# A change to a kernel

A Trainium2 kernel in Tile for eight cores. Each change is traced through the code before it is run; then its result is given, and at the end why.

## The inputs

From the reference program:

~~~python
kernel_name = 'mk_seq_postln_d1_jaxref_r8_6560d0'
~~~

The reference program's inputs, by name, type and shape, before any split over the cores:

~~~text
L0_attn_x: bfloat16 [8, 1024, 128]
L0_attn_in_proj_w: bfloat16 [128, 772]
L0_attn_conv_w: bfloat16 [4, 512]
L0_attn_conv_b: bfloat16 [512]
L0_attn_norm_w: bfloat16 [256]
L0_attn_out_proj_w: bfloat16 [256, 128]
L0_attn_dt_bias: bfloat16 [4]
L0_attn_A_log: bfloat16 [4]
L0_attn_D: bfloat16 [4]
L0_ffn_router_w: bfloat16 [128, 14]
L0_ffn_rms_w: bfloat16 [14, 128]
L0_ffn_w1: bfloat16 [14, 128, 256]
L0_ffn_w2: bfloat16 [14, 256, 128]
L0_ffn_rms_w_s: bfloat16 [2, 128]
L0_ffn_w1_s: bfloat16 [2, 128, 256]
L0_ffn_w2_s: bfloat16 [2, 256, 128]
~~~

## The kernel

This version passes the check below.

~~~python
from concourse import mybir
import concourse.bass as bass
from concourse.libnrt import PhysicalAddress, get_dma_mask_from_physical, logical_to_physical_core_id
F32 = mybir.dt.float32
BF = mybir.dt.bfloat16
ALU = mybir.AluOpType
ACTF = mybir.ActivationFunctionType
AX = mybir.AxisListType
RMS_EPS = 1.1920929e-07
LN_EPS = 1e-05
MIX_EPS = 1e-05
GATE_EPS = 1e-09
def input_shard_spec():
    return {"L0_attn_x": (("core_a", "core_b", "hbm"), None, None)}
AHEAD = 40.0
class Plan:
    BANKS = {"h1": (0, 1, 2), "y": (3,), "mm": (4, 5, 6, 7), "pj": (0, 1, 2, 4, 5, 6, 7)}
    COLD = 6.0
    def __init__(self):
        self.ops = []
        self.writer = {}
        self.readers = {}
    def op(self, eng, cost=None, fn=None, r=(), w=(), done=0.0, bias=0.0, ps=(), tag=None):
        i = len(self.ops)
        deps = set()
        for k in r:
            if k in self.writer:
                deps.add(self.writer[k])
        for k in w:
            if k in self.writer:
                deps.add(self.writer[k])
            deps |= self.readers.get(k, set())
        deps.discard(i)
        for k in r:
            self.readers.setdefault(k, set()).add(i)
        for k in w:
            self.writer[k] = i
            self.readers[k] = set()
        alts = {eng: (cost, fn)} if isinstance(eng, str) else dict(eng)
        alts = {e: (*v, 0.0)[:3] for e, v in alts.items()}
        self.ops.append(dict(i=i, alts=alts, deps=deps, done=done,
                             weight=min(v[0] for v in alts.values()) + bias, tag=tag,
                             ps=[k for k in (*r, *w, *ps) if isinstance(k, Bank)]))
    def order(self):
        ops = self.ops
        users = [[] for _ in ops]
        left = [len(o["deps"]) for o in ops]
        for o in ops:
            for d in o["deps"]:
                users[d].append(o["i"])
        for o in reversed(ops):
            o["prio"] = -o["weight"] - o["done"] + min((ops[u]["prio"] - 0.1 for u in users[o["i"]]), default=0.0)
        uses = {}
        for o in ops:
            for b in set(o["ps"]):
                uses[b] = uses.get(b, 0) + 1
        ready = {}
        avail = [0.0] * len(ops)
        for o in ops:
            if not left[o["i"]]:
                for e in o["alts"]:
                    ready.setdefault(e, set()).add(o["i"])
        free = {}
        bank_free = {k: 0.0 for k in range(8)}
        out = []
        while len(out) < len(ops):
            best = None
            for eng, rs in ready.items():
                t0 = free.get(eng, 0.0)
                cand = []
                for i in rs:
                    t = max(t0, avail[i] + ops[i]["alts"][eng][2])
                    opens = [b for b in set(ops[i]["ps"]) if b.bank is None]
                    if opens:
                        ks = [k for k in self.BANKS[opens[0].cls] if bank_free[k] is not None]
                        if not ks:
                            continue
                        t = max(t, min(bank_free[k] for k in ks))
                    cand.append((t, ops[i]["prio"], i))
                if not cand:
                    continue
                t = min(c[0] for c in cand)
                pick = min(c for c in ((p, i, s) for s, p, i in cand) if c[2] <= t + 1e-9)
                key = (pick[2], pick[0], pick[1])
                if best is None or key < best[0]:
                    best = (key, eng, pick[1])
            assert best is not None, "no operation can start"
            (t, _, _), eng, i = best
            o = ops[i]
            for b in set(o["ps"]):
                if b.bank is None:
                    b.bank = min((k for k in self.BANKS[b.cls] if bank_free[k] is not None), key=lambda k: bank_free[k])
                    bank_free[b.bank] = None
            cost, o["fn"], _ = o["alts"][eng]
            if eng == "PE" and t < self.COLD:
                cost *= 1.6
            end = t + cost
            free[eng] = end
            o.update(eng=eng, t=t, end=end)
            for e in o["alts"]:
                ready[e].discard(i)
            out.append(o)
            for b in set(o["ps"]):
                uses[b] -= 1
                if not uses[b]:
                    bank_free[b.bank] = end + 0.12
            for u in users[i]:
                same = eng in ops[u]["alts"]
                lat = o["done"] + (0.0 if same and eng == "PE" else 0.06 if same else 0.12)
                avail[u] = max(avail[u], end + lat)
                left[u] -= 1
                if not left[u]:
                    for e in ops[u]["alts"]:
                        ready.setdefault(e, set()).add(u)
        return out
class Bank:
    def __init__(self, cls, shape, dtype=F32):
        self.cls, self.shape, self.dtype, self.bank, self.tiles = cls, shape, dtype, None, None
    def __getitem__(self, idx):
        t = self.tiles[self.bank]
        n = 1
        for s in self.shape[1:]:
            n *= s
        if self.dtype == F32:
            ap = t[0:self.shape[0], 0:n]
        else:
            ap = t[0:self.shape[0], 0:n // 2].bitcast(self.dtype)
        if len(self.shape) > 2:
            names = "abcd"[:len(self.shape) - 1]
            ap = ap.rearrange(f"p ({' '.join(names)}) -> p {' '.join(names)}",
                              **{k: s for k, s in zip(names, self.shape[1:])})
        return ap[idx]
def send_to_rank0(tc, cc, sem, land, src):
    for arm in tc.SwitchCoreId([mybir.EngineType.Pool], n=256):
        node = arm.node_id_4
        base = arm.logical - arm.logical % 8
        phys = [logical_to_physical_core_id(base + r, node) for r in range(8)]
        masks = [get_dma_mask_from_physical(p, phys[0]) for p in phys]
        rank = arm.logical % 8
        pa = PhysicalAddress.from_phys(phys[0], node_id=node)
        cc.remote_dma(land[:, rank], src, remote_sem=sem, pid=pa.pnc, routing_id=pa.rid, dma_engine_mask=masks[rank])
        if rank == 0:
            cc.wait_inc(sem, sum(bin(m).count("1") for m in masks), acquire=[land])
def kernel(tc, ins, outs):
    nc = tc.nc
    V, S, P, T = nc.vector, nc.scalar, nc.gpsimd, nc.tensor
    out = outs[0]
    x_in = ins["L0_attn_x"]
    pl = Plan()
    op = pl.op
    import contextlib
    es = contextlib.ExitStack()
    with es:
        cst = es.enter_context(tc.sbuf_pool(name="cst", bufs=1))
        psp = es.enter_context(tc.psum_pool(name="psp", bufs=1))
        drm = es.enter_context(tc.tile_pool(name="drm", bufs=1, space=bass.MemoryType.DRAM))
        banks = [psp.tile([128, 512], F32, name=f"bank{i}") for i in range(8)]
        def bank(cls, shape, dtype=F32):
            b = Bank(cls, shape, dtype)
            b.tiles = banks
            return b
        def tl(shape, dtype, name):
            return cst.tile(shape, dtype, name=name)
        x_sb = tl([128, 4, 2, 128], BF, "x_sb")
        xv = x_in[0, :, :].rearrange("(q p c) d -> p q c d", q=4, c=2)
        w_in = tl([128, 772], BF, "w_in")
        cw = tl([128, 4, 512], BF, "cw")
        wc = tl([128, 4, 512], BF, "wc")
        bc = [tl([128, 4], BF, f"bc{i}") for i in range(3)]
        veca = tl([6, 128], BF, "veca")
        vecb = tl([16, 128], BF, "vecb")
        va_ = tl([128, 6], F32, "va_")
        vb_ = tl([128, 16], F32, "vb_")
        cbx = tl([128, 256], BF, "cbx")
        wo = tl([128, 2, 128], BF, "wo")
        won = tl([128, 2, 128], BF, "won")
        wr = tl([128, 14], BF, "wr")
        w1 = tl([128, 16, 256], BF, "w1")
        w1r = tl([128, 16, 256], BF, "w1r")
        w2 = tl([128, 16, 2, 128], BF, "w2")
        ones = tl([128, 128], BF, "ones")
        ident = tl([128, 128], BF, "ident")
        idD = tl([128, 4, 128], BF, "idD")
        tri = tl([128, 128], BF, "tri")
        low = tl([128, 128], BF, "low")
        mhalf = tl([128, 8], F32, "mhalf")
        xT = tl([128, 3 + 1024], BF, "xT")
        every = [tl([128, 8, 2, 128], BF, f"every{q}") for q in range(4)]
        gscr = drm.tile([4, 14, 256], BF, name="gscr")
        DMA = 1.6
        def copy(n, dst, src, r, w, pen=0.3):
            op({"ACT": (0.1 + n * 0.00085, lambda: S.copy(dst(), src())),
                "DVE": (0.07 + n * 0.00104, lambda: V.tensor_copy(dst(), src()), pen)}, r=r, w=w)
        def load(eng, dst, src, key, us, cost=0.4):
            e = {"SP": nc.sync, "ACT": nc.scalar, "POOL": nc.gpsimd}[eng]
            op(eng, cost, lambda: e.dma_start(out=dst, in_=src), w=[key], done=DMA + us)
        load("SP", x_sb[:, 0:2], xv[:, 0:2], "x0", 0.4)
        load("ACT", x_sb[:, 2:4], xv[:, 2:4], "x1", 0.4)
        load("SP", w_in[:], ins["L0_attn_in_proj_w"][:, :], "w_in", 0.8)
        load("POOL", bc[0][:], ins["L0_attn_dt_bias"][:].partition_broadcast(128), "bc0", 0.7, 0.55)
        load("POOL", bc[1][:], ins["L0_attn_A_log"][:].partition_broadcast(128), "bc1", 0.7, 0.55)
        op("POOL", 0.1, lambda: P.memset(ones[:], 1.0), w=["ones"])
        op("POOL", 0.2, lambda: P.affine_select(out=ident[:], in_=ones[:], pattern=[[-1, 128]],
                                                compare_op=ALU.is_equal, fill=0.0, base=0, channel_multiplier=1),
           r=["ones"], w=["ident"])
        cwv = ins["L0_attn_conv_w"][:, :]
        load("ACT", cw[:, :, 256:512], cwv[:, 256:512].partition_broadcast(128), "cwb", 1.6)
        op("ACT", 1.3, lambda: S.preload_act_table_set("natural_log_exp_and_others"), w=["table"])
        load("SP", veca[2:6], ins["L0_attn_conv_b"][:].rearrange("(a b) -> a b", b=128), "veca1", 1.5)
        load("SP", veca[0:2], ins["L0_attn_norm_w"][:].rearrange("(a b) -> a b", b=128), "veca0", 0.5)
        op("DVE", 0.1, lambda: V.memset(xT[:, 0:3], 0.0), w=["xTz"])
        op("DVE", 0.1, lambda: V.memset(cbx[:], 0.0), w=["cbx"])
        load("SP", cw[:, :, 0:256], cwv[:, 0:256].partition_broadcast(128), "cwx", 2.4)
        load("SP", cbx[0:1], ins["L0_attn_conv_b"][0:256].unsqueeze(0), "cbx", 1.0)
        op("POOL", 0.2, lambda: P.affine_select(out=tri[:], in_=ones[:], pattern=[[1, 128]], compare_op=ALU.is_ge,
                                                fill=0.0, base=0, channel_multiplier=-1), r=["ones"], w=["tri"])
        op("POOL", 0.2, lambda: P.affine_select(out=low[:], in_=ones[:], pattern=[[-1, 128]], compare_op=ALU.is_gt,
                                                fill=0.0, base=0, channel_multiplier=1), r=["ones"], w=["low"])
        op("POOL", 0.05, lambda: P.memset(mhalf[:], -0.5), w=["mhalf"])
        load("POOL", bc[2][:], ins["L0_attn_D"][:].partition_broadcast(128), "bc2", 0.3, 0.55)
        load("POOL", vecb[0:14], ins["L0_ffn_rms_w"][:, :], "vecb0", 0.5, 0.55)
        load("POOL", vecb[14:16], ins["L0_ffn_rms_w_s"][:, :], "vecb1", 0.5, 0.55)
        load("SP", wo[:], ins["L0_attn_out_proj_w"][:, :].rearrange("(k p) f -> p k f", k=2), "wo", 0.4)
        load("SP", wr[:], ins["L0_ffn_router_w"][:, :], "wr", 0.3)
        load("SP", w1[:, 14:16], ins["L0_ffn_w1_s"][:, :, :].rearrange("e d h -> d e h"), "w1s", 0.4)
        load("SP", w1[:, 0:14], ins["L0_ffn_w1"][:, :, :].rearrange("e d h -> d e h"), "w1", 2.8)
        load("SP", w2[:, 14:16], ins["L0_ffn_w2_s"][:, :, :].rearrange("e (p k) d -> p e k d", k=2), "w2s", 3.2)
        load("SP", w2[:, 0:14], ins["L0_ffn_w2"][:, :, :].rearrange("e (p k) d -> p e k d", k=2), "w2", 6.0)
        for q in range(4):
            for k in range(0, 8, 2):
                op("POOL", 0.47, lambda q=q, k=k: P.memset(every[q][:, k:k + 2], 0.0),
                   w=[("every", q, k)], tag="memset")
        for h in range(2):
            pt = bank("mm", [128, 2, 2, 128], BF)
            def tr(h=h, pt=pt):
                for q in range(2):
                    for c in range(2):
                        T.transpose(pt[:, q, c], x_sb[:, 2 * h + q, c], ident[:])
            op("PE", 0.45, tr, r=[f"x{h}", "ident"], w=[pt])
            for q in range(2):
                def cp(h=h, q=q, pt=pt):
                    return (xT[:, 3 + 512 * h + 256 * q:259 + 512 * h + 256 * q].rearrange("d (p c) -> d c p", c=2),
                            pt[:, q])
                op({"DVE": (0.34, lambda cp=cp: V.tensor_copy(*cp())), "ACT": (0.3, lambda cp=cp: S.copy(*cp()))},
                   r=[pt], w=[f"xT{2 * h + q}"])
        s3 = [128, 8, 4]
        h3 = [128, 4, 4]
        u, au, eu, lu, dt = (tl(s3, F32, n) for n in ("u", "au", "eu", "lu", "dt"))
        a = tl(s3, BF, "a")
        nA = tl([128, 4], F32, "nA")
        op("ACT", 0.1, lambda: S.activation(nA[:], bc[1][:], ACTF.Exp), r=["bc1", "table"], w=["nA"])
        def softplus(h):
            dps = bank("mm", h3)
            hs = slice(4 * h, 4 * h + 4)
            def f():
                for c in range(4):
                    cg = 4 * h + c
                    T.matmul(dps[:, c], lhsT=xT[:, 3 + 128 * cg:131 + 128 * cg], rhs=w_in[:, 768:772], start=True,
                             stop=True)
            op("PE", 0.1, f, r=[f"xT{2 * h}", f"xT{2 * h + 1}", "w_in"], w=[dps])
            op("DVE", 0.1, lambda: V.tensor_tensor(u[:, hs], dps[:], bc[0][:].unsqueeze(1).to_broadcast(h3), ALU.add),
               r=[dps, "bc0"], w=[("u", h)])
            op("DVE", 0.1, lambda: V.scalar_tensor_tensor(au[:, hs], u[:, hs], -1.0, u[:, hs], ALU.mult, ALU.min),
               r=[("u", h)], w=[("au", h)])
            op("ACT", 0.12, lambda: S.activation(eu[:, hs], au[:, hs], ACTF.Exp), r=[("au", h), "table"], w=[("eu", h)])
            op("ACT", 0.12, lambda: S.activation(lu[:, hs], eu[:, hs], ACTF.Ln, bias=1.0), r=[("eu", h)], w=[("lu", h)])
            op("DVE", 0.1, lambda: V.scalar_tensor_tensor(dt[:, hs], u[:, hs], 0.0, lu[:, hs], ALU.max, ALU.add),
               r=[("u", h), ("lu", h)], w=[("dt", h)])
            op("DVE", 0.1, lambda: V.scalar_tensor_tensor(a[:, hs], dt[:, hs], -1.0,
                                                          nA[:].unsqueeze(1).to_broadcast(h3), ALU.mult, ALU.mult),
               r=[("dt", h), "nA"], w=[("a", h)])
        softplus(0)
        softplus(1)
        E = [tl([128, 4, 128], BF, f"E{c}") for c in range(8)]
        ecd = tl([128, 2, 8, 4], F32, "ecd")
        def decay(c):
            aV = tl([128, 4, 128], BF, f"aV{c}")
            def f(e):
                e.tensor_tensor(aV[:], tri[:].unsqueeze(1).to_broadcast([128, 4, 128]),
                                a[:, c].unsqueeze(2).to_broadcast([128, 4, 128]), ALU.mult)
            op({"DVE": (0.62, lambda: f(V)), "POOL": (1.1, lambda: f(P))},
               r=["tri", ("a", c // 4)], w=[("aV", c)])
            d = bank("mm", [128, 4, 128])
            op("PE", 0.3, lambda: T.matmul(d[:], lhsT=low[:], rhs=aV[:], start=True, stop=True), r=["low", ("aV", c)],
               w=[d])
            op("ACT", 0.5, lambda: S.activation(E[c][:], d[:], ACTF.Exp), r=[d, "table"], w=[("E", c)])
        def wconv(lo, key):
            op("DVE", 0.65, lambda: V.tensor_tensor(
                wc[:, :, lo:lo + 256], w_in[:, 256 + lo:512 + lo].unsqueeze(1).to_broadcast([128, 4, 256]),
                cw[:, :, lo:lo + 256], ALU.mult), r=["w_in", key], w=[f"wc{lo}"])
        wconv(256, "cwb")
        for c in range(8):
            decay(c)
        cps = bank("mm", [128, 2, 8, 4])
        def f():
            T.matmul(cps[:, 0], lhsT=tri[:], rhs=a[:], start=True, stop=True)
            T.matmul(cps[:, 1], lhsT=ones[:], rhs=a[:], start=True, stop=True)
        op("PE", 0.1, f, r=["tri", "ones", ("a", 0), ("a", 1)], w=[cps])
        op("ACT", 0.12, lambda: S.activation(ecd[:], cps[:], ACTF.Exp), r=[cps, "table"], w=["ecd"])
        wconv(0, "cwx")
        op("ACT", 1.3, lambda: S.preload_act_table_set("silu_and_others"), w=["table"])
        vps = bank("mm", [128, 32], BF)
        op("PE", 0.1, lambda: T.transpose(vps[:, 0:6], veca[:], ident[0:6, 0:6]), r=["veca0", "veca1", "ident"], w=[vps])
        op("DVE", 0.1, lambda: V.tensor_copy(va_[:], vps[:, 0:6]), r=[vps], w=["va_"])
        def f():
            for k in range(2):
                V.tensor_scalar(won[:, k], wo[:, k], va_[:, k:k + 1], None, ALU.mult)
        op("DVE", 0.35, f, r=["wo", "va_"], w=["won"])
        vpb = bank("mm", [128, 16], BF)
        op("PE", 0.1, lambda: T.transpose(vpb[:], vecb[:], ident[0:16, 0:16]), r=["vecb0", "vecb1", "ident"], w=[vpb])
        op("DVE", 0.1, lambda: V.tensor_copy(vb_[:], vpb[:]), r=[vpb], w=["vb_"])
        op("POOL", 1.15, lambda: P.tensor_tensor(
            idD[:], ident[:].unsqueeze(1).to_broadcast([128, 4, 128]),
            bc[2][:].unsqueeze(2).to_broadcast([128, 4, 128]), ALU.mult), r=["ident", "bc2"], w=["idD"])
        for n, e in enumerate((14, 15, *range(14))):
            op({"POOL": (0.46, lambda e=e: P.tensor_scalar(w1r[:, e], w1[:, e], vb_[:, e:e + 1], 1.0, ALU.mult, ALU.mult)),
                "DVE": (0.2, lambda e=e: V.tensor_scalar(w1r[:, e], w1[:, e], vb_[:, e:e + 1], None, ALU.mult), 4.0)},
               r=["w1" if e < 14 else "w1s", "vb_"], w=[("w1r", e)])
        state = {"prev": None}
        Q = {}
        def project(q):
            t0 = 3 + 256 * q
            xk = ["xTz" if q == 0 else f"xT{q - 1}", f"xT{q}"]
            BC = tl([128, 2, 256], BF, f"BC{q}")
            ps = bank("pj", [128, 2, 256])
            for fc in range(2):
                for j0 in (0, 2):
                    def f(fc=fc, j0=j0):
                        for j in (j0, j0 + 1):
                            T.matmul(ps[:, fc], lhsT=wc[:, j, 256 + 128 * fc:384 + 128 * fc],
                                     rhs=xT[:, t0 - j:t0 - j + 256], start=(j == 0), stop=(j == 3))
                    op("PE", 0.27, f, r=[*xk, "wc256"], w=[ps])
            for fc in range(2):
                op("ACT", 0.38, lambda fc=fc: S.activation(BC[:, fc], ps[:, fc], ACTF.Silu, bias=va_[:, 4 + fc:5 + fc]),
                   r=[ps, "va_", "table"], w=[("BC", q, fc)])
            BT, CT = BC[:, 0], BC[:, 1]
            xs = tl([128, 2, 256], BF, f"xs{q}")
            px = bank("pj", [128, 2, 256])
            def f():
                T.matmul(px[:], lhsT=ones[:], rhs=cbx[:].unsqueeze(1).to_broadcast([128, 2, 256]), start=True, stop=False)
            op("PE", 0.28, f, r=["cbx", "ones"], w=[px])
            for i in range(2):
                for j0 in (0, 2):
                    def f(i=i, j0=j0):
                        ts = t0 + 128 * i
                        for j in (j0, j0 + 1):
                            T.matmul(px[:, i], lhsT=xT[:, ts - j:ts - j + 128], rhs=wc[:, j, 0:256], start=False,
                                     stop=(i == 1 and j == 3))
                    op("PE", 0.27, f, r=[*xk, "wc0"], w=[px])
            op("ACT", 0.5, lambda: S.activation(xs[:], px[:], ACTF.Silu), r=[px, "table"], w=[("xs", q)])
            bps = bank("mm", [128, 2, 128], BF)
            def f():
                for c in range(2):
                    T.transpose(bps[:, c], BT[:, 128 * c:128 * (c + 1)], ident[:])
            op("PE", 0.16, f, r=[("BC", q, 0), "ident"], w=[bps])
            Btm = tl([128, 2, 128], BF, f"Btm{q}")
            copy(256, lambda: Btm[:], lambda: bps[:], r=[bps], w=[("Btm", q)])
            gps = bank("mm", [128, 2, 128])
            def f():
                for c in range(2):
                    sl = slice(128 * c, 128 * (c + 1))
                    T.matmul(gps[:, c], lhsT=BT[:, sl], rhs=CT[:, sl], start=True, stop=True)
            op("PE", 0.16, f, r=[("BC", q, 0), ("BC", q, 1)], w=[gps])
            Gm = tl([128, 2, 128], BF, f"Gm{q}")
            op("DVE", 0.34, lambda: V.tensor_tensor(Gm[:], gps[:], tri[:].unsqueeze(1).to_broadcast([128, 2, 128]),
                                                    ALU.mult), r=[gps, "tri"], w=[("Gm", q)])
            zs = tl([128, 2, 256], BF, f"zs{q}")
            pz = bank("pj", [128, 2, 256])
            def f():
                for i in range(2):
                    T.matmul(pz[:, i], lhsT=xT[:, t0 + 128 * i:t0 + 128 * i + 128], rhs=w_in[:, 0:256], start=True,
                             stop=True)
            op("PE", 0.28, f, r=[*xk[1:], "w_in"], w=[pz])
            op("ACT", 0.5, lambda: S.activation(zs[:], pz[:], ACTF.Silu), r=[pz, "table"], w=[("zs", q)])
            Q[q] = CT, xs, Btm, Gm, zs
        def mamba(q):
            CT, xs, Btm, Gm, zs = Q[q]
            gT = tl([128, 2, 256], BF, f"gT{q}")
            h4 = [128, 4, 64]
            for c in range(2):
                cg = 2 * q + c
                x4 = xs[:, c].rearrange("p (h f) -> p h f", h=4)
                sl = slice(128 * c, 128 * (c + 1))
                M = tl([128, 4, 128], BF, f"M{cg}")
                op("DVE", 0.34, lambda c=c, cg=cg, M=M: V.tensor_tensor(
                    M[:], E[cg][:], Gm[:, c].unsqueeze(1).to_broadcast([128, 4, 128]), ALU.mult),
                   r=[("E", cg), ("Gm", q)], w=[("M", cg)])
                xdt = tl(h4, BF, f"xdt{cg}")
                op({"POOL": (0.58, lambda x4=x4, cg=cg, xdt=xdt: P.tensor_tensor(
                    xdt[:], x4, dt[:, cg].unsqueeze(2).to_broadcast(h4), ALU.mult)),
                    "DVE": (0.34, lambda x4=x4, cg=cg, xdt=xdt: V.tensor_tensor(
                    xdt[:], x4, dt[:, cg].unsqueeze(2).to_broadcast(h4), ALU.mult))},
                   r=[("xs", q), ("dt", q // 2)], w=[("xdt", cg)])
                prev = state["prev"]
                pk = ("S", cg - 1)
                if cg < 7:
                    xw = tl(h4, BF, f"xw{cg}")
                    op({"POOL": (0.58, lambda cg=cg, xdt=xdt, xw=xw: P.tensor_tensor(
                        xw[:], xdt[:], E[cg][:, :, 127:128].to_broadcast(h4), ALU.mult)),
                    "DVE": (0.34, lambda cg=cg, xdt=xdt, xw=xw: V.tensor_tensor(
                        xw[:], xdt[:], E[cg][:, :, 127:128].to_broadcast(h4), ALU.mult))},
                       r=[("xdt", cg), ("E", cg)], w=[("xw", cg)])
                    wps = bank("mm", h4)
                    if prev is not None:
                        Sd = tl(h4, BF, f"Sd{cg}")
                        op({"POOL": (0.58, lambda cg=cg, Sd=Sd, prev=prev: P.tensor_tensor(
                            Sd[:], prev[:], ecd[:, 1, cg].unsqueeze(2).to_broadcast(h4), ALU.mult)),
                    "DVE": (0.34, lambda cg=cg, Sd=Sd, prev=prev: V.tensor_tensor(
                            Sd[:], prev[:], ecd[:, 1, cg].unsqueeze(2).to_broadcast(h4), ALU.mult))},
                           r=[pk, "ecd"], w=[("Sd", cg)])
                        op("PE", 0.14, lambda wps=wps, Sd=Sd: T.matmul(wps[:], lhsT=ident[:], rhs=Sd[:], start=True,
                                                                      stop=False), r=[("Sd", cg), "ident"], w=[wps])
                    op("PE", 0.14, lambda wps=wps, xw=xw, c=c, prev=prev: T.matmul(
                        wps[:], lhsT=Btm[:, c], rhs=xw[:], start=(prev is None), stop=True),
                       r=[("Btm", q), ("xw", cg)], w=[wps])
                    nxt = tl(h4, BF, f"S{cg}")
                    copy(256, lambda nxt=nxt: nxt[:], lambda wps=wps: wps[:], r=[wps], w=[("S", cg)])
                    state["prev"] = nxt
                Y = bank("mm", [128, 2, 256])
                if prev is not None:
                    op("PE", 0.14, lambda Y=Y, sl=sl, prev=prev: T.matmul(Y[:, 1], lhsT=CT[:, sl], rhs=prev[:], start=True,
                                                                          stop=True), r=[("BC", q, 1), pk], w=[Y])
                def f(Y=Y, c=c, M=M, xdt=xdt, prev=prev):
                    for hd in range(4):
                        o = Y[:, 0, 64 * hd:64 * hd + 64]
                        T.matmul(o, lhsT=idD[:, hd], rhs=xs[:, c, 64 * hd:64 * hd + 64], start=(hd == 0), stop=False)
                        T.matmul(o, lhsT=M[:, hd], rhs=xdt[:, hd], start=False, stop=(prev is None and hd == 3))
                op("PE", 0.3, f, r=["idD", ("xs", q), ("M", cg), ("xdt", cg)], w=[Y])
                if prev is not None:
                    t1 = tl(h4, BF, f"t1{cg}")
                    op("DVE", 0.34, lambda Y=Y, t1=t1, cg=cg: V.tensor_tensor(
                        t1[:], Y[:, 1].rearrange("p (h f) -> p h f", h=4),
                        ecd[:, 0, cg].unsqueeze(2).to_broadcast(h4), ALU.mult), r=[Y, "ecd"], w=[("t1", cg)])
                    op("PE", 0.14, lambda Y=Y, t1=t1: T.matmul(Y[:, 0], lhsT=ident[:], rhs=t1[:], start=False, stop=True),
                       r=[("t1", cg), "ident"], w=[Y])
                g = tl([128, 2, 128], BF, f"g{cg}")
                op("DVE", 0.34, lambda Y=Y, g=g, c=c: V.tensor_tensor(g[:].rearrange("p k f -> p (k f)"), Y[:, 0],
                                                                      zs[:, c], ALU.mult),
                   r=[Y, ("zs", q)], w=[("g", cg)])
                gTp = bank("mm", [128, 2, 128], BF)
                def f(g=g, gTp=gTp):
                    for k in range(2):
                        T.transpose(gTp[:, k], g[:, k], ident[:])
                op("PE", 0.16, f, r=[("g", cg), "ident"], w=[gTp])
                copy(256, lambda sl=sl: gT[:, :, sl], lambda gTp=gTp: gTp[:], r=[gTp], w=[("gT", q, c)])
            gTk = [("gT", q, 0), ("gT", q, 1)]
            gsq = tl([128, 2, 256], BF, f"gsq{q}")
            op({"DVE": (0.34, lambda: V.tensor_tensor(gsq[:], gT[:], gT[:], ALU.mult)),
                "ACT": (0.54, lambda: S.activation(gsq[:], gT[:], ACTF.Square))}, r=gTk, w=[("gsq", q)])
            osb = bank("mm", [128, 258])
            g4 = gT[:].rearrange("d k (p c) -> d k c p", c=2)
            q4 = gsq[:].rearrange("d k (p c) -> d k c p", c=2)
            def f():
                for c in range(2):
                    for k in range(2):
                        T.matmul(osb[:, 128 * c:128 * c + 128], lhsT=g4[:, k, c], rhs=won[:, k], start=(k == 0), stop=(k == 1))
            op("PE", 0.3, f, r=[*gTk, "won"], w=[osb])
            def f():
                for c in range(2):
                    for k in range(2):
                        T.matmul(osb[:, 256 + c:257 + c], lhsT=q4[:, k, c], rhs=ones[:, 0:1], start=(k == 0), stop=(k == 1))
            op("PE", 0.2, f, r=[("gsq", q), "ones"], w=[osb])
            ms, rg, rat = (tl([128, 2], F32, f"{n}{q}") for n in ("ms", "rg", "rat"))
            op("DVE", 0.07, lambda: V.tensor_scalar(ms[:], osb[:, 256:258], 1.0 / 256, MIX_EPS, ALU.mult, ALU.add), r=[osb],
               w=[("ms", q)])
            op("POOL", 0.65, lambda: P.tensor_tensor(rg[:], ms[:], mhalf[:, 0:2], ALU.pow), r=[("ms", q), "mhalf"],
               w=[("rg", q)])
            xm = tl([128, 2, 128], F32, f"xm{q}")
            st = tl([128, 2, 6], F32, f"st{q}")
            mv = tl([128, 2, 2], F32, f"mv{q}")
            for c in range(2):
                op("DVE", 0.27, lambda c=c: V.scalar_tensor_tensor(xm[:, c], osb[:, 128 * c:128 * c + 128], rg[:, c:c + 1], x_sb[:, q, c],
                                                                   ALU.mult, ALU.add),
                   r=[osb, ("rg", q), f"x{q // 2}"], w=[("xm", q, c)])
                op("DVE", 0.2, lambda c=c: V.bn_stats(st[:, c], xm[:, c]), r=[("xm", q, c)], w=[("st", q, c)])
                op("DVE", 0.08, lambda c=c: V.bn_aggr(mv[:, c], st[:, c]), r=[("st", q, c)], w=[("mv", q, c)])
            va = tl([128, 2, 2], F32, f"va{q}")
            rr = tl([128, 2, 2], F32, f"rr{q}")
            mvk = [("mv", q, 0), ("mv", q, 1)]
            op("DVE", 0.07, lambda: V.tensor_scalar(va[:, 0], mv[:, :, 1], 1.0 + RMS_EPS, RMS_EPS * LN_EPS, ALU.mult,
                                                    ALU.add), r=mvk, w=[("va", q, 0)])
            op("DVE", 0.07, lambda: V.tensor_scalar(va[:, 1], mv[:, :, 1], LN_EPS, None, ALU.add), r=mvk,
               w=[("va", q, 1)])
            for i in range(2):
                op("POOL", 0.65, lambda i=i: P.tensor_tensor(rr[:, i], va[:, i], mhalf[:, 0:2], ALU.pow),
                   r=[("va", q, i), "mhalf"], w=[("rr", q, i)])
            hb = tl([128, 2, 128], BF, f"hb{q}")
            for c in range(2):
                op("DVE", 0.26, lambda c=c: V.tensor_scalar(hb[:, c], xm[:, c], mv[:, c, 0:1], rr[:, 0, c:c + 1],
                                                            ALU.subtract, ALU.mult),
                   r=[("xm", q, c), ("mv", q, c), ("rr", q, 0)], w=[("hb", q, c)])
            tps = bank("mm", [128, 2, 128], BF)
            def f():
                for c in range(2):
                    T.transpose(tps[:, c], hb[:, c], ident[:])
            op("PE", 0.16, f, r=[("hb", q, 0), ("hb", q, 1), "ident"], w=[tps])
            hT = tl([128, 256], BF, f"hT{q}")
            copy(256, lambda: hT[:], lambda: tps[:].rearrange("p c f -> p (c f)"), r=[tps], w=[("hT", q)])
            def f():
                V.tensor_tensor(rat[:], rr[:, 0], va[:, 0], ALU.mult)
                V.tensor_tensor(rat[:], rat[:], rr[:, 1], ALU.mult)
            op("DVE", 0.2, f, r=[("rr", q, 0), ("rr", q, 1), ("va", q, 0)], w=[("rat", q)])
            lps = bank("mm", [128, 2, 14])
            def f():
                for c in range(2):
                    T.matmul(lps[:, c], lhsT=hT[:, 128 * c:128 * (c + 1)], rhs=wr[:], start=True, stop=True)
            op("PE", 0.14, f, r=[("hT", q), "wr"], w=[lps])
            sh = [128, 2, 14]
            m8 = tl([128, 2, 8], F32, f"m8{q}")
            ul, sel, th, dn, ex = (tl(sh, F32, f"{n}{q}") for n in ("ul", "sel", "th", "dn", "ex"))
            z1, z2 = (tl([128, 2, 1], F32, f"{n}{q}") for n in ("z1", "z2"))
            gate = tl(sh, BF, f"gate{q}")
            def f():
                for c in range(2):
                    V.max(m8[:, c], lps[:, c])
                V.tensor_tensor(ul[:], lps[:], m8[:, :, 0:1].to_broadcast(sh), ALU.subtract)
                V.tensor_tensor(sel[:], lps[:], m8[:, :, 1:2].to_broadcast(sh), ALU.is_ge)
                V.tensor_tensor(ul[:], ul[:], rat[:].unsqueeze(2).to_broadcast(sh), ALU.mult)
            op("DVE", 0.65, f, r=[lps, ("rat", q)], w=[("ul", q)])
            op("ACT", 0.14, lambda: S.activation(th[:], ul[:], ACTF.Tanh, scale=0.5), r=[("ul", q), "table"],
               w=[("th", q)])
            def f():
                V.tensor_scalar(dn[:], th[:], -1.0, 1.0, ALU.mult, ALU.add)
                V.reciprocal(dn[:], dn[:])
                V.scalar_tensor_tensor(ex[:], th[:], 1.0, dn[:], ALU.add, ALU.mult)
                V.tensor_reduce(z1[:], ex[:], AX.X, ALU.add)
                V.tensor_tensor(ex[:], ex[:], sel[:], ALU.mult)
                V.tensor_reduce(z2[:], ex[:], AX.X, ALU.add)
                V.scalar_tensor_tensor(z2[:], z1[:], GATE_EPS, z2[:], ALU.mult, ALU.add)
                V.reciprocal(z2[:], z2[:])
                V.tensor_tensor(gate[:], ex[:], z2[:].to_broadcast(sh), ALU.mult)
            op("DVE", 1.4, f, r=[("th", q), ("ul", q)], w=[("gate", q)], bias=AHEAD)
            gtp = bank("mm", [14, 2, 128], BF)
            def f():
                for c in range(2):
                    T.transpose(gtp[:, c], gate[:, c], ident[:])
            op("PE", 0.16, f, r=[("gate", q), "ident"], w=[gtp])
            gt = tl([14, 256], BF, f"gt{q}")
            copy(256, lambda: gt[:], lambda: gtp[:].rearrange("p c f -> p (c f)"), r=[gtp], w=[("gt", q)])
            gb = tl([128, 14, 256], BF, f"gb{q}")
            op("SP", 0.4, lambda: nc.sync.dma_start(out=gscr[q], in_=gt[:]), r=[("gt", q)], w=[("gscr", q)], done=1.8)
            for i in range(2) if q else (1,):
                op("SP", 0.4, lambda i=i: nc.sync.dma_start(
                    out=gb[:, 7 * i:7 * i + 7].rearrange("p a b -> p (a b)"),
                    in_=gscr[q, 7 * i:7 * i + 7].flatten().partition_broadcast(128)),
                   r=[("gscr", q)], w=[("gb", q, i)], done=3.0 + 1.0 * i)
            Q[q] = hT, xm, rr, gb, gate
        NHS, NHG = 12, 6
        hsb = [tl([128, 2, 256], BF, f"hs{i}") for i in range(NHS)]
        hgb = [tl([128, 2, 256], BF, f"hg{i}") for i in range(NHG)]
        count = [0]
        def moe(q):
            hT, xm, rr, gb, gate = Q[q]
            y = bank("y", [128, 2, 128])
            done = [0]
            for n, e in enumerate((14, 15, *range(14))):
                i = count[0]
                count[0] += 1
                hs, hg = hsb[i % NHS], hgb[i % NHG]
                ps = bank("h1", [128, 2, 256])
                def f(e=e, ps=ps):
                    for k in range(2):
                        T.matmul(ps[:, k], lhsT=w1r[:, e, k::2], rhs=hT[:], start=True, stop=True)
                op("PE", 0.27, f, r=[("w1r", e), ("hT", q)], w=[ps])
                op("ACT", 0.48, lambda hs=hs, ps=ps: S.activation(hs[:], ps[:], ACTF.Silu), r=[ps, "table"],
                   w=[("hs", i % NHS)])
                src, key = hs, ("hs", i % NHS)
                if e < 14:
                    if q == 0 and e < 7:
                        gp = bank("mm", [128, 2, 128])
                        def f(e=e, gp=gp):
                            for c in range(2):
                                T.matmul(gp[:, c], lhsT=gate[:, c, e:e + 1].to_broadcast([128, 128]), rhs=ident[:],
                                         start=True, stop=True)
                        op("PE", 0.15, f, r=[("gate", q), "ident"], w=[gp])
                        cost, gk = 0.61, gp
                        gsrc = lambda gp=gp: gp[:].rearrange("p c f -> p (c f)")
                    else:
                        cost, gk = 0.335, ("gb", q, e // 7)
                        gsrc = lambda e=e: gb[:, e]
                    def f(en, hs=hs, hg=hg, gsrc=gsrc):
                        en.tensor_tensor(hg[:], hs[:], gsrc().unsqueeze(1).to_broadcast([128, 2, 256]), ALU.mult)
                    alts = {"DVE": (cost, lambda f=f: f(V))}
                    if gk[0] == "gb" if isinstance(gk, tuple) else False:
                        alts["POOL"] = (1.12, lambda f=f: f(P), 0.2)
                    op(alts, r=[key, gk], w=[("hg", i % NHG)])
                    src, key = hg, ("hg", i % NHG)
                def f(e=e, src=src):
                    done[0] += 1
                    for c in range(2):
                        for k in range(2):
                            T.matmul(y[:, c], lhsT=src[:, k, 128 * c:128 * (c + 1)], rhs=w2[:, e, k],
                                     start=(done[0] == 1 and k == 0 and c == 0),
                                     stop=(done[0] == 16 and k == 1 and c == 1))
                op("PE", 0.27, f, r=[key, "w2" if e < 14 else "w2s"], w=[("y", q, n)], ps=[y],
                   bias=8.7 * (3 - q) + 0.54 * (15 - n))
            r = tl([128, 2, 128], F32, f"r{q}")
            st = tl([128, 2, 6], F32, f"st2{q}")
            mv = tl([128, 2, 2], F32, f"mv2{q}")
            va = tl([128, 2], F32, f"va2{q}")
            rs = tl([128, 2], F32, f"rs2{q}")
            mine = tl([128, 2, 128], BF, f"mine{q}")
            for c in range(2):
                op("DVE", 0.27, lambda c=c: V.scalar_tensor_tensor(r[:, c], xm[:, c], rr[:, 1, c:c + 1], y[:, c], ALU.mult,
                                                                   ALU.add),
                   r=[y, *[("y", q, n) for n in range(16)], ("xm", q, c), ("rr", q, 1)], w=[("r", q, c)])
                op("DVE", 0.2, lambda c=c: V.bn_stats(st[:, c], r[:, c]), r=[("r", q, c)], w=[("st2", q, c)])
                op("DVE", 0.08, lambda c=c: V.bn_aggr(mv[:, c], st[:, c]), r=[("st2", q, c)], w=[("mv2", q, c)])
            op("DVE", 0.07, lambda: V.tensor_scalar(va[:], mv[:, :, 1], LN_EPS, None, ALU.add),
               r=[("mv2", q, 0), ("mv2", q, 1)], w=[("va2", q)])
            op("POOL", 0.65, lambda: P.tensor_tensor(rs[:], va[:], mhalf[:, 0:2], ALU.pow), r=[("va2", q), "mhalf"],
               w=[("rs2", q)])
            for c in range(2):
                def f(en, c=c):
                    en.tensor_scalar(mine[:, c], r[:, c], mv[:, c, 0:1], rs[:, c:c + 1], ALU.subtract, ALU.mult)
                op({"DVE": (0.26, lambda f=f: f(V), 0.0 if q == 3 else 1.0), "POOL": (0.78, lambda f=f: f(P))},
                   r=[("r", q, c), ("mv2", q, c), ("rs2", q)], w=[("mine", q, c)])
            ev = every[q]
            op("POOL", 0.5, lambda: send_to_rank0(tc, cc, cc.sems[q], ev[:].rearrange("p r c d -> p r (c d)"),
                                                  mine[:].rearrange("p c d -> p (c d)")),
               r=[("mine", q, 0), ("mine", q, 1)], w=[("every", q), *[("every", q, k) for k in range(0, 8, 2)]], done=2.0, tag="send")
            ov = out[:, 256 * q:256 * (q + 1), :].rearrange("r (p c) d -> p r c d", c=2)
            for i in range(2):
                e, eng = (nc.scalar, "ACT") if q == 3 and i else (nc.sync, "SP")
                op(eng, 0.4, lambda e=e, i=i: e.dma_start(out=ov[:, 4 * i:4 * i + 4], in_=ev[:, 4 * i:4 * i + 4]),
                   r=[("every", q)], w=[("out", q, i)])
        for q in range(4):
            project(q)
            mamba(q)
        for q in range(4):
            moe(q)
        order = pl.order()
        Plan.last = order
        sends = es.enter_context(tc.manual_schedule())
        cc = None
        first = next(n for n, o in enumerate(order) if o["tag"] == "send")
        memsets = max(n for n, o in enumerate(order) if o["tag"] == "memset")
        with contextlib.ExitStack() as cs:
            for n, o in enumerate(order):
                o["fn"]()
                if n == memsets:
                    assert n < first
                    cc = cs.enter_context(tc.collective(replica_groups=[list(range(8))],
                                                        shared_outs=[ev[:] for ev in every], sems=4))
~~~

## The check

Each version is built for the chip and then run in the instruction-level simulator with its race detector on. The run must end, and the outputs must be finite and agree with the reference within bounds. A version can fail by a data race, a semaphore race, a deadlock, NaN or inf, wrong values, a read of memory that it has not written, or a refusal by the build. The simulator fills memory that was never written with NaN and refuses most reads of bytes that still belong to an earlier tile. Tile gives a tile its slot at its first write; tiles of one tag take their slots in the order in which the code first writes them, while other ready work may be reordered; a deadlock over slots is found when the kernel is built.

## Change 1, to the kernel above

~~~diff
--- before.py
+++ after.py
@@ -175,8 +175,9 @@
         wo = tl([128, 2, 128], BF, "wo")
         won = tl([128, 2, 128], BF, "won")
         wr = tl([128, 14], BF, "wr")
+        wrh = tl([128, 14], BF, "wrh")
         w1 = tl([128, 16, 256], BF, "w1")
-        w1r = tl([128, 16, 256], BF, "w1r")
+        w1r = w1
         w2 = tl([128, 16, 2, 128], BF, "w2")
         ones = tl([128, 128], BF, "ones")
         ident = tl([128, 128], BF, "ident")
@@ -306,6 +307,7 @@
             for k in range(2):
                 V.tensor_scalar(won[:, k], wo[:, k], va_[:, k:k + 1], None, ALU.mult)
         op("DVE", 0.35, f, r=["wo", "va_"], w=["won"])
+        op("DVE", 0.07, lambda: V.tensor_scalar(wrh[:], wr[:], 0.5, None, ALU.mult), r=["wr"], w=["wrh"])
         vpb = bank("mm", [128, 16], BF)
         op("PE", 0.1, lambda: T.transpose(vpb[:], vecb[:], ident[0:16, 0:16]), r=["vecb0", "vecb1", "ident"], w=[vpb])
         op("DVE", 0.1, lambda: V.tensor_copy(vb_[:], vpb[:]), r=[vpb], w=["vb_"])
@@ -496,40 +498,40 @@
             op("PE", 0.16, f, r=[("hb", q, 0), ("hb", q, 1), "ident"], w=[tps])
             hT = tl([128, 256], BF, f"hT{q}")
             copy(256, lambda: hT[:], lambda: tps[:].rearrange("p c f -> p (c f)"), r=[tps], w=[("hT", q)])
-            def f():
-                V.tensor_tensor(rat[:], rr[:, 0], va[:, 0], ALU.mult)
-                V.tensor_tensor(rat[:], rat[:], rr[:, 1], ALU.mult)
-            op("DVE", 0.2, f, r=[("rr", q, 0), ("rr", q, 1), ("va", q, 0)], w=[("rat", q)])
+            op("POOL", 0.15, lambda: P.tensor_tensor(rat[:], rr[:, 1], rr[:, 0], ALU.divide),
+               r=[("rr", q, 0), ("rr", q, 1)], w=[("rat", q)])
             lps = bank("mm", [128, 2, 14])
             def f():
                 for c in range(2):
-                    T.matmul(lps[:, c], lhsT=hT[:, 128 * c:128 * (c + 1)], rhs=wr[:], start=True, stop=True)
-            op("PE", 0.14, f, r=[("hT", q), "wr"], w=[lps])
+                    T.matmul(lps[:, c], lhsT=hT[:, 128 * c:128 * (c + 1)], rhs=wrh[:], start=True, stop=True)
+            op("PE", 0.14, f, r=[("hT", q), "wrh"], w=[lps])
             sh = [128, 2, 14]
             m8 = tl([128, 2, 8], F32, f"m8{q}")
-            ul, sel, th, dn, ex = (tl(sh, F32, f"{n}{q}") for n in ("ul", "sel", "th", "dn", "ex"))
-            z1, z2 = (tl([128, 2, 1], F32, f"{n}{q}") for n in ("z1", "z2"))
+            ul, sel, sele, th, dn, nu, ex, exs = (
+                tl(sh, F32, f"{n}{q}") for n in ("ul", "sel", "sele", "th", "dn", "nu", "ex", "exs"))
+            z = tl([128, 2, 1], F32, f"z{q}")
             gate = tl(sh, BF, f"gate{q}")
             def f():
                 for c in range(2):
                     V.max(m8[:, c], lps[:, c])
                 V.tensor_tensor(ul[:], lps[:], m8[:, :, 0:1].to_broadcast(sh), ALU.subtract)
-                V.tensor_tensor(sel[:], lps[:], m8[:, :, 1:2].to_broadcast(sh), ALU.is_ge)
-                V.tensor_tensor(ul[:], ul[:], rat[:].unsqueeze(2).to_broadcast(sh), ALU.mult)
-            op("DVE", 0.65, f, r=[lps, ("rat", q)], w=[("ul", q)])
-            op("ACT", 0.14, lambda: S.activation(th[:], ul[:], ACTF.Tanh, scale=0.5), r=[("ul", q), "table"],
-               w=[("th", q)])
-            def f():
-                V.tensor_scalar(dn[:], th[:], -1.0, 1.0, ALU.mult, ALU.add)
-                V.reciprocal(dn[:], dn[:])
-                V.scalar_tensor_tensor(ex[:], th[:], 1.0, dn[:], ALU.add, ALU.mult)
-                V.tensor_reduce(z1[:], ex[:], AX.X, ALU.add)
-                V.tensor_tensor(ex[:], ex[:], sel[:], ALU.mult)
-                V.tensor_reduce(z2[:], ex[:], AX.X, ALU.add)
-                V.scalar_tensor_tensor(z2[:], z1[:], GATE_EPS, z2[:], ALU.mult, ALU.add)
-                V.reciprocal(z2[:], z2[:])
-                V.tensor_tensor(gate[:], ex[:], z2[:].to_broadcast(sh), ALU.mult)
-            op("DVE", 1.4, f, r=[("th", q), ("ul", q)], w=[("gate", q)], bias=AHEAD)
+            op("DVE", 0.38, f, r=[lps], w=[("ul", q)], done=0.05)
+            op("DVE", 0.1, lambda: V.tensor_tensor(sel[:], lps[:], m8[:, :, 1:2].to_broadcast(sh), ALU.is_ge),
+               r=[lps, ("ul", q)], w=[("sel", q)], done=0.05)
+            op("DVE", 0.1, lambda: V.tensor_scalar(sele[:], sel[:], GATE_EPS, None, ALU.add), r=[("sel", q)],
+               w=[("sele", q)])
+            for c in range(2):
+                op("ACT", 0.13, lambda c=c: S.activation(th[:, c], ul[:, c], ACTF.Tanh, scale=rat[:, c:c + 1]),
+                   r=[("ul", q), ("rat", q), "table"], w=[("th", q, c)])
+            def f():
+                P.tensor_scalar(dn[:], th[:], -1.0, 1.0, ALU.mult, ALU.add)
+                P.tensor_scalar(nu[:], th[:], 1.0, None, ALU.add)
+                P.tensor_tensor(ex[:], nu[:], dn[:], ALU.divide)
+                P.tensor_tensor(exs[:], ex[:], sele[:], ALU.mult)
+                P.tensor_reduce(z[:], exs[:], AX.X, ALU.add)
+                P.tensor_tensor(exs[:], ex[:], sel[:], ALU.mult)
+                P.tensor_tensor(gate[:], exs[:], z[:].to_broadcast(sh), ALU.divide)
+            op("POOL", 1.5, f, r=[("th", q, 0), ("th", q, 1), ("sel", q), ("sele", q)], w=[("gate", q)], bias=AHEAD)
             gtp = bank("mm", [14, 2, 128], BF)
             def f():
                 for c in range(2):
@@ -545,7 +547,7 @@
                     in_=gscr[q, 7 * i:7 * i + 7].flatten().partition_broadcast(128)),
                    r=[("gscr", q)], w=[("gb", q, i)], done=3.0 + 1.0 * i)
             Q[q] = hT, xm, rr, gb, gate
-        NHS, NHG = 12, 6
+        NHS, NHG = 25, 12
         hsb = [tl([128, 2, 256], BF, f"hs{i}") for i in range(NHS)]
         hgb = [tl([128, 2, 256], BF, f"hg{i}") for i in range(NHG)]
         count = [0]
~~~

### Trace

1. Hunks in order.
   - (a) New tile `wrh` [128,14] BF; `w1r = w1` replaces a separate 8192-byte tile.
   - (b) New DVE op writes `wrh` = 0.5·`wr`.
   - (c) `rat` becomes one Pool divide of `rr[:, 1]` by `rr[:, 0]`.
   - (d) The router matmul reads `wrh`.
   - (e) New tiles `sele`, `nu`, `exs`, `z` per q; `z1`, `z2` go.
   - (f) The DVE block splits into `ul`, `sel`, `sele`; Tanh becomes two ACT ops with `scale=rat[:, c:c + 1]`.
   - (g) The gate arithmetic moves to Pool, with divides and a `tensor_reduce`.
   - (h) `NHS, NHG` go from 12, 6 to 25, 12.

   No semaphore, PSUM class or remote write is edited.

2. Aliasing: can an expert's weights be read unscaled, or scaled twice? The loads write `w1[:, 14:16]` under "w1s" and `w1[:, 0:14]` under "w1". The scale op for e reads that key and `vb_`, and writes `("w1r", e)`. The loop `(14, 15, *range(14))` visits each e once: 14 first, 0 third, 13 last, so each slice is scaled once. `alts` offers Pool or DVE, and only the chosen `fn` is called. The only matmul reader is `lhsT=w1r[:, e, k::2]` with `r=[("w1r", e), ("hT", q)]`, so it follows the scaling in the plan. At the Tile level it is the same tile and the same bytes, so the DMA write, the in-place rewrite and the PE read are tracked accesses. Input and output coincide exactly, element for element. The Vector page warns about partial overlap under 2x_2P; with exact coincidence each port rewrites only what it has read. Nothing else reads the raw `w1`.

3. Does `wrh` exist before the first router matmul? `r=["wr"], w=["wrh"]` follows the load, and the matmul has `r=[("hT", q), "wrh"]`. Halving a bf16 value is exact for ordinary magnitudes. `lps` is therefore exactly half the old logits; the order within `V.max` and the `is_ge` threshold keep their choices.

4. Is the new `rat` the same quantity? Before it was `rr0·va0·rr1`, with `rr0 = va0^-0.5`. Since rr0·va0 = 1/rr0, the new rr1/rr0 agrees up to rounding. `va0` has an added RMS_EPS·LN_EPS and a variance near that of real rows, so rr0 is finite and positive. Shapes: `rr[:, 1]`, `rr[:, 0]` and `rat` are all [128,2] F32 in SBUF. The keys `("rr", q, 0)` and `("rr", q, 1)` cover both operands. Both producers are Pool pow ops on the same partitions, so no other core's partitions are involved.

5. Tanh argument: the old form was tanh(0.5·ul·rat). The new one is tanh(rat·ul') with ul' = ul/2, the same number. `scale` takes a [128,1] F32 pointer operand, which the ScalarE page allows. For c=0 it is `rat[:, 0:1]` with `th[:, 0]` [128,14]; for c=1 `rat[:, 1:2]`. Keys `("ul", q)` and `("rat", q)` are listed, and "table" is the silu set, where Tanh ran before.

6. Gate values: is any divisor zero? `ul` ≤ 0 because the maximum is subtracted, and rat > 0, so th lies in [-1, 0]. `dn` = 1 − th lies in [1, 2] and `nu` in [0, 1]; `ex` = nu/dn lies in [0, 1], equal to e^x. For the top expert th = 0 and ex = 1. `sele` = sel + 1e-9; in fp32 it rounds to 1 where sel is 1 and stays 1e-9 elsewhere. `z` = Σ ex·sele is Σ over the selected plus 1e-9 times the rest; the old denominator added 1e-9 times the selected too, far below the bounds. z ≥ 1. Then `exs` is rewritten with ex·sel and divided by z. That rewrite follows the reduce that reads `exs`, a WAR inside one Pool sequence on the same 16 partitions per core, and Tile tracks it as well.

7. Who writes each name first? `m8` and `ul` come in the first DVE op; `sel` lists `("ul", q)`, which covers `m8`. `sele` reads `sel`. The Pool op lists both th halves, `sel` and `sele`. `gate` is bf16, read by the transpose and by moe under `("gate", q)`. The `lps` bank counts its uses: the PE write, then two DVE readers through `r=[lps, ...]`, so the bank is freed after `sel`. No removed block carried a hand-written wait.

8. Are the Pool operands legal? `dn`, `nu`, `ex`, `exs`, `z`, `th`, `sel` are SBUF tiles; the two readers of `lps`, which is PSUM, remain on DVE. The `P.tensor_scalar(nu[:], th[:], 1.0, None, ALU.add)` form has one operation. `P.tensor_reduce(z[:], exs[:], AX.X, ALU.add)` reduces the 14 free elements into F32, so no low-precision accumulation. The Trainium skill recommends VectorE for a free-axis reduce and states no prohibition for GpSimd; that does not prove the builder accepts it, nor the divide. This stays an open risk.

9. Space. `w1r` frees 8192 bytes; hs grows 13·1024 and hg 6·1024, 19456 together. Sum per partition, tiles rounded to 32 bytes:
   - Fixed tiles through `every`: 51040.
   - Softplus tiles 736, E 8192, `ecd` 256, aV 8192: 68416.
   - project, 4·4096: 84800.
   - Chunk tiles (M 8192, xdt 4096, xw 3584, Sd 3072, S 3584, t1 3584, g 4096 = 30208): 115008.
   - Per-q mamba tiles, 4·13216 (gb 7168, gT, gsq, xm and the eight router tiles 1024 each, hb, hT, gt 512 each, small ones 416): 167872.
   - hs 25600, hg 12288: 205760.
   - moe tail, 4·1696: 212544.

   Against about 212,800 bytes (about 208 KiB), a few hundred bytes remain. It fits, tightly; any further reservation by the builder is not shown.

10. Rotation: i runs 0 to 63. i=0 takes hs0, hg unused (expert 14); i=24 hs24, i=25 back to hs0 and 63 hs13. `hg` at i=2 is hg2, at i=14 hg2 again. Keys `("hs", i % NHS)` and `("hg", i % NHG)` give the WAR on the operation that read the slot, so the reuse is ordered.

11. Schedule: can the new Pool load break the order or the assertion `n < first`? Sends write the `("every", q, k)` keys that the memsets write, so each send depends on its own q's memsets only. The last memset of q=3 might come after the first send, which needs moe(0) finished. Memsets have no dependency and cost 0.47 each, ready from the start. They compete with Pool work; with 16 of them, 7.5 µs, idle Pool time before all of q=0's sixteen experts are done is ample. The order emitted is topological, so no wait cycle arises.

12. Weighing: arithmetic, keys and aliasing close. The riskiest new access is the in-place `w1r[:, e]` rewrite, closed by `r=["w1" if e < 14 else "w1s", "vb_"], w=[("w1r", e)]` and the matmul's `("w1r", e)`. What remains is a build refusal, through the narrow margin or Pool's reduce and divide. The forecast is a pass.

Verdict before the run: it passes the check (chance of passing: 77 in 100).

### Result

The version was refused by the build.

~~~text
AssertionError: tensor_tensor on nc.gpsimd: divide with in0 dt.float32, in1 dt.float32 and out dt.float32 has no Pool-engine datapath: with a floating-point out the Pool engine runs only pow, or add, subtract and mult on floating-point inputs (neuron-cc: NCC_IBIR766 "the Pool engine only supports pow/add/subtract/mult for float TensorTensor", or NCC_IXCG966 / NCC_IXCG083 when in0 is a 32- or 64-bit integer); use nc.vector.tensor_tensor
~~~

## Trying a fix

The build refuses a `tensor_tensor` on `nc.gpsimd` with `divide` and two float32 inputs and a float32 output; for a floating-point output that engine has only pow, add, subtract and mult. Step 8 left this as an open risk. Change 1 wrote three such divides: `rat` and `ex`, both all-float32 and so either may be the one reported (likely `rat`, which is needed first), and `gate`, whose output is BF and is barred by the same rule. A repair needs the same quotients from legal operations. `rat` can be `rr0*va0*rr1`, with the key `("va", q, 0)` added. `ex` and `gate` can multiply by `dn` and `z` raised to -1. Only columns 0:2 of `mhalf` are read, so columns 2:4 can hold the exponent. This keeps the work on Pool as the change intended.

~~~diff
--- before.py
+++ after.py
@@ -219,4 +219,5 @@
                                                 fill=0.0, base=0, channel_multiplier=1), r=["ones"], w=["low"])
         op("POOL", 0.05, lambda: P.memset(mhalf[:], -0.5), w=["mhalf"])
+        op("POOL", 0.05, lambda: P.memset(mhalf[:, 2:4], -1.0), r=["mhalf"], w=["mone"])
         load("POOL", bc[2][:], ins["L0_attn_D"][:].partition_broadcast(128), "bc2", 0.3, 0.55)
         load("POOL", vecb[0:14], ins["L0_ffn_rms_w"][:, :], "vecb0", 0.5, 0.55)
@@ -499,6 +500,8 @@
             hT = tl([128, 256], BF, f"hT{q}")
             copy(256, lambda: hT[:], lambda: tps[:].rearrange("p c f -> p (c f)"), r=[tps], w=[("hT", q)])
-            op("POOL", 0.15, lambda: P.tensor_tensor(rat[:], rr[:, 1], rr[:, 0], ALU.divide),
-               r=[("rr", q, 0), ("rr", q, 1)], w=[("rat", q)])
+            def f():
+                P.tensor_tensor(rat[:], rr[:, 0], va[:, 0], ALU.mult)
+                P.tensor_tensor(rat[:], rat[:], rr[:, 1], ALU.mult)
+            op("POOL", 0.3, f, r=[("rr", q, 0), ("rr", q, 1), ("va", q, 0)], w=[("rat", q)])
             lps = bank("mm", [128, 2, 14])
             def f():
@@ -527,10 +530,13 @@
                 P.tensor_scalar(dn[:], th[:], -1.0, 1.0, ALU.mult, ALU.add)
                 P.tensor_scalar(nu[:], th[:], 1.0, None, ALU.add)
-                P.tensor_tensor(ex[:], nu[:], dn[:], ALU.divide)
+                P.tensor_tensor(dn[:], dn[:], mhalf[:, 2:4].unsqueeze(2).to_broadcast(sh), ALU.pow)
+                P.tensor_tensor(ex[:], nu[:], dn[:], ALU.mult)
                 P.tensor_tensor(exs[:], ex[:], sele[:], ALU.mult)
                 P.tensor_reduce(z[:], exs[:], AX.X, ALU.add)
                 P.tensor_tensor(exs[:], ex[:], sel[:], ALU.mult)
-                P.tensor_tensor(gate[:], exs[:], z[:].to_broadcast(sh), ALU.divide)
-            op("POOL", 1.5, f, r=[("th", q, 0), ("th", q, 1), ("sel", q), ("sele", q)], w=[("gate", q)], bias=AHEAD)
+                P.tensor_tensor(z[:], z[:], mhalf[:, 2:4].unsqueeze(2), ALU.pow)
+                P.tensor_tensor(gate[:], exs[:], z[:].to_broadcast(sh), ALU.mult)
+            op("POOL", 2.8, f, r=[("th", q, 0), ("th", q, 1), ("sel", q), ("sele", q), "mone"], w=[("gate", q)],
+               bias=AHEAD)
             gtp = bank("mm", [14, 2, 128], BF)
             def f():
~~~

All three divides become pow or mult, which the message allows. `dn` lies in [1, 2] and `z` is at least 1, so both reciprocals are finite and `gate` keeps its value. No tile is added, so step 9's narrow margin stands. The remaining risks are a refusal of the free-axis `P.tensor_reduce`, which the first message may have hidden, and that narrow margin. Together they leave a moderate chance of passing. Chance of passing: 64 in 100.

The patched version was refused by the build.

~~~text
AssertionError: assertion failed: (engine == EngineType::DVE &&
matches!(axis, AxisListType::X | AxisListType::XY | AxisListType::XYZ |
AxisListType::XYZW)) ||
(engine == EngineType::Pool &&
matches!(axis, AxisListType::C | AxisListType::XYZWC))
~~~

### A second try, on top of the first

The first fault is gone: the build now gets past the replaced `rat` and `ex` operations and stops at a fault that the refused divide had hidden. The new assertion lets the DVE reduce along X, XY, XYZ or XYZW and the Pool engine only along C or XYZWC. The one reduce that change 1 put on Pool is `P.tensor_reduce(z[:], exs[:], AX.X, ALU.add)`, so axis X meets neither branch; step 8 had left the reduce open too. The sum runs over the 14 experts, so the axis must stay X and the engine must be DVE, where `z1` and `z2` were reduced before the change. The repair splits the Pool operation around that one line, with keys for `exs` and `z`, so that the plan puts each part on its own engine. No other Pool reduce is printed.

~~~diff
--- before.py
+++ after.py
@@ -533,10 +533,11 @@
                 P.tensor_tensor(ex[:], nu[:], dn[:], ALU.mult)
                 P.tensor_tensor(exs[:], ex[:], sele[:], ALU.mult)
-                P.tensor_reduce(z[:], exs[:], AX.X, ALU.add)
+            op("POOL", 1.7, f, r=[("th", q, 0), ("th", q, 1), ("sele", q), "mone"], w=[("exs", q)])
+            op("DVE", 0.1, lambda: V.tensor_reduce(z[:], exs[:], AX.X, ALU.add), r=[("exs", q)], w=[("z", q)])
+            def f():
                 P.tensor_tensor(exs[:], ex[:], sel[:], ALU.mult)
                 P.tensor_tensor(z[:], z[:], mhalf[:, 2:4].unsqueeze(2), ALU.pow)
                 P.tensor_tensor(gate[:], exs[:], z[:].to_broadcast(sh), ALU.mult)
-            op("POOL", 2.8, f, r=[("th", q, 0), ("th", q, 1), ("sel", q), ("sele", q), "mone"], w=[("gate", q)],
-               bias=AHEAD)
+            op("POOL", 1.1, f, r=[("z", q), ("sel", q), "mone"], w=[("exs", q), ("gate", q)], bias=AHEAD)
             gtp = bank("mm", [14, 2, 128], BF)
             def f():
~~~

The reduce runs on DVE along X, which the assertion allows. The key `("exs", q)` orders it after the product, and `("z", q)` orders the last Pool part, which rewrites `exs`, after it. The operations before the reduce were built already; those after it are pow and mult again. No tile is added. What remains is step 9's narrow margin, should the builder reserve more, and a small risk in the reordered schedule. Chance of passing: 78 in 100.

The patched version passed the check.

The passing run confirms pow and multiply on Pool and the X reduce on DVE, only together; it was not run on a chip. The patch cures both faults and gives up the sum's place on Pool and the shorter `rat`. The first try says of `rat` and `ex` that "either may be the one reported"; each `ex` needs `th`, which needs its `rat`, so a `rat` divide comes first.

## Why change 1 failed

The builder's messages give both rules: a floating-point output leaves Pool `tensor_tensor` only pow, add, subtract and mult, and a free-axis reduce belongs to DVE. Before the change nothing broke them: Pool's `tensor_tensor` calls used only `ALU.pow` and `ALU.mult`, the gate's divisions were `V.reciprocal` and a multiply, and both of its sums were `V.tensor_reduce`.

On a chip. The build refuses this version, so no program exists and nothing reaches a chip.

The trace in hindsight. Step 4 took the new `rat` quotient and tested value, shape, keys and partitions, not the operation on its engine. Step 8 asked the right question and left both the reduce and the divide unproven; the runs show that both were refused. Step 12 then ranked that risk beside the narrow margin and forecast a pass.

The operations that the code used before the change were a signal for each fault, but no proof: the exact rules are the builder's.

Step 11 is right that a send depends only on its own q's memsets. Nothing in the dependencies orders the first send after q=3's memsets, so the assertion rests on the list scheduler's timing, which the step estimated and did not compute. Step 9's total was not needed for either failure, but the patched version, with the same tiles, passed, so the space sufficed.

To carry over. When arithmetic moves to Pool, check each operation against what that engine accepts: a floating-point `tensor_tensor` there takes pow, add, subtract and mult, not divide, and a `tensor_reduce` along the free axis alone has to stay on DVE.
